# A change to a kernel

A Trainium2 kernel in raw Bass for eight cores. Each change is traced through the code before it is run; then its result is given, and at the end why.

## The inputs

From the reference program:

~~~python
kernel_name = 'mk_hybrid_d1_jaxref_r4_8f8ef9'
~~~

The reference program's inputs, by name, type and shape, before any split over the cores:

~~~text
L0_attn_a_x: float32 [8, 1024, 256]
L0_attn_a_wq: float32 [256, 256]
L0_attn_a_wk: float32 [256, 256]
L0_attn_a_wv: float32 [256, 256]
L0_attn_a_wo: float32 [256, 256]
L0_attn_a_wg1: float32 [256, 128]
L0_attn_a_wg2: float32 [128, 256]
L0_attn_a_norm_w: float32 [256]
L0_attn_b_Wq: float32 [256, 256]
L0_attn_b_bq: float32 [256]
L0_attn_b_Wk: float32 [256, 256]
L0_attn_b_bk: float32 [256]
L0_attn_b_Wv: float32 [256, 256]
L0_attn_b_bv: float32 [256]
L0_attn_b_Wo: float32 [256, 256]
L0_attn_b_bo: float32 [256]
L0_ffn_w_gate: float32 [704, 256]
L0_ffn_w_up: float32 [704, 256]
L0_ffn_w_down: float32 [256, 704]
~~~

## The kernel

This version passes the check below. Parts that the changes do not touch are left out, as marked.

~~~python
import numpy as np
from contextlib import ExitStack
import concourse.bass as bass
from concourse import mybir
F32 = mybir.dt.float32
BF16 = mybir.dt.bfloat16
I32 = mybir.dt.int32
ALU = mybir.AluOpType
ACT = mybir.ActivationFunctionType
AX = mybir.AxisListType
P = 128
D = 256
KD = D // P
INNER = 704
# ... lines 15 to 21 left out
class Sems:
    def __init__(self, nc, ctx, prefix):
        self.nc, self.ctx, self.prefix, self.made = nc, ctx, prefix, {}
    def __getitem__(self, name):
        if name not in self.made:
            self.made[name] = self.ctx.enter_context(self.nc.semaphore(f"{self.prefix}_{name}"))
# ... lines 28 to 36 left out
        self.name, self.made, self.n, self.data = name, made, n, data
# ... lines 38 to 44 left out
        self.nc, self.done, self.q = nc, done, q
# ... lines 46 to 113 left out
FFN_SEMS = ("stats", "moments", "rstd", "xn", "x_amax", "x_scale", "x_recip", "x_inv", "x_normed", "x_power", "x_magic", "x_rounded", "xq", "var_eps", "x_shifted", "x", "silu", "up", "h", "h_amax", "h_scale", "h_recip", "h_inv", "h_normed", "x_turned", "h_power", "h_magic", "h_rounded", "hq", "down", "h_turned", "h_shifted", "xqT", "gate", "hqT")
class Front:
    READY = 2
    def __init__(self, nc, ctx, tag, mem, buffers):
        self.nc, self.x, self.minus_half = nc, mem["x"], mem["minus_half"]
        self.done, self.b = Sems(nc, ctx, tag), buffers
        self.x_rows = Quantiser(nc, self.done, Quantised(
            name="x", made="xn", n=D // FP4_BLOCK, data=buffers["xn"], scale=buffers["scale"], inv=buffers["inv"],
            magic=buffers["magic"], out=buffers["xq"]))
    def statistics(self, dve, j):
        p, done = j % 2, self.done
# ... lines 125 to 130 left out
        p, done, rstd = j % 2, self.done, self.b["rstd"]
# ... lines 132 to 137 left out
    def normalise(self, dve, j):
        p, done = j % 2, self.done
        dve.wait_ge(done["rstd"], j + 1)
        if j >= 2:
            dve.wait_ge(done["xq"], j - 1)
        self.nc.vector.tensor_scalar(self.b["xn"][:, p, :], self.x[:, j, :], self.b["mv"][:, p, 0:1],
                                     self.b["rstd"][:, p, :], ALU.subtract, ALU.mult).then_inc(done["xn"], 1)
def front_buffers(sb):
    return {"stats": sb("stats", [P, 2, 6]), "mv": sb("mv", [P, 2, 2]), "rstd": sb("rstd", [P, 2, 1]),
            "xn": sb("xn", [P, 2, D]), "scale": sb("scale", [P, 2, D // FP4_BLOCK]),
            "inv": sb("inv", [P, 2, D // FP4_BLOCK]), "magic": sb("magic", [P, 2, D]), "xq": sb("xq", [P, 2, D])}
# ... lines 149 to 155 stand in the diff
    HALF = INNER // 2
    x = mem["x"]
    with ExitStack() as ctx:
        done = front.done
        def sb(name, shape, dt=F32):
            return ctx.enter_context(nc.sbuf_tensor(f"{tag}_{name}", shape, dt))
        def ps(name, shape, dt=F32):
            return ctx.enter_context(nc.psum_tensor(f"{tag}_{name}", shape, dt))
        def there(j):
            return 0 <= j < tiles
# ... lines 166 to 172 stand in the diff
        hinv = sb("hinv", [P, 2, HB])
# ... lines 174 to 183 stand in the diff
            return ap.rearrange("p (a n) -> p a n", a=2)
        X = front.x_rows
        H = Quantiser(nc, done, Quantised(name="h", made="h", n=HB, data=h, scale=hscale, inv=hinv, magic=hmagic,
                                          out=hq))
        LEFT, RIGHT = slice(0, 4 * P), slice(4 * P, INNER)
        def in_parts(j):
            return not attention and j == tiles - 1
        def ahead(j):
            return front.READY <= j < tiles
        if attention:
            proj = Projection(sb, ps, done, attention)
            proj.free_banks = [ap[:, a, :] for ap in (gate_ps, up_ps) for a in range(2)]
            last_slot, tail_end = TAIL_SLOT, tiles + ROWS_LAG
        else:
            proj, last_slot, tail_end = None, tiles + 2, tiles + 2
        if proj:
            unit_banks = [hT_ps[:, 0:4, :].rearrange("p n t -> p (n t)"), hT_ps[:, 4:8, :].rearrange("p n t -> p (n t)"),
                          shared_ps[:, :, :].rearrange("p a n -> p (a n)"), proj.misc[:, :], up_ps[:, 0, :],
                          up_ps[:, 1, :]]
        @block.sync
        def _(sp):
            if proj:
                sp.wait_ge(done["x_turned"], 1)
                sp.wait_ge(done["xqT"], 1)
                sp.wait_ge(done["stats"], front.READY + 1)
                sp.wait_ge(done["var_eps"], front.READY + 1)
                old.clear(sp)
                sp.sem_inc(attention["cleared"], 1)
            for n, (to, source) in enumerate(stores):
                sp.wait_ge(done["x"], tiles * (n + 1) // len(stores))
                sp.dma_start(to, source).then_inc(stored, 16)
            if stores:
                sp.wait_ge(stored, 16 * len(stores))
        @block.vector
        def _(dve):
            V = nc.vector
            def gated(j, p):
                dve.wait_ge(done["silu"], j + 1)
                dve.wait_ge(done["up"], j + 1)
# ... lines 223 to 268 left out
            def slot(t, p):
                if proj and t == 2:
                    dve.wait_ge(attention["cleared"], 1)
# ... lines 272 to 303 left out
            def first_maxima(units):
                for u in units:
                    ph, i, hh, half = UNITS[u]
                    dve.wait_ge(attention["done"]["unit"], u + 1)
                    V.tensor_reduce(attention["maxes"][:, ph, hh, i % HALF_TILES, half:half + 1],
                                    unit_banks[u % len(unit_banks)][:, 0:unit_keys(i, half)[0]], AX.X,
                                    ALU.max).then_inc(attention["done"]["unit_max"], 1)
# ... lines 311 to 336 left out
        def _(pool):
# ... lines 338 to 368 left out
            def slot(t, p):
                if proj and t == 2:
                    pool.wait_ge(attention["cleared"], 1)
# ... lines 372 to 395 left out
        def _(act):
            A = nc.scalar.activation
            def project_turned(c):
# ... lines 399 to 401 left out
                A(proj.xnT[:, :, :], proj.bank_turned(c, "x")[:, 0:KD, :], ACT.Copy).then_inc(done["p_xnT"], 1)
            def project_qk_out(c):
# ... lines 404 to 406 left out
                A(proj.qk[:, c % 2, :], proj.bank(c, "qk"), ACT.Copy).then_inc(done["p_qk_out"], 1)
            def project_v_out(c):
                act.wait_ge(done["p_v_mm"], c + 1)
                A(attention["V"][:, c, 0:HEADS_B * VW].rearrange("p (h n) -> p h n", n=VW)[:, :, 0:DH],
                  proj.by_head(proj.bank(c, "v")[:, 0:D]), ACT.Copy).then_inc(done["p_v_out"], 1)
# ... lines 412 to 414 left out
            def project_first_part(c):
# ... lines 416 to 418 left out
                for a in range(2):
                    last = A(proj.copies(c, a, 0), copied(proj.whole(c, a), a, 0), ACT.Copy)
                last.then_inc(done["p_part0"], 1)
            def project_second_part(c):
                act.wait_ge(done["p_rest"], c + 1)
                for a in range(2):
                    last = A(proj.copies(c, a, 1), copied(proj.left(a), a, 1), ACT.Copy)
                last.then_inc(done["p_part1"], 1)
            def project_rows_out(t, n):
# ... lines 428 to 431 left out
                A(proj.rows_of(c, n), proj.rows_bank(c, n), ACT.Copy).then_inc(done["p_rows_s"], 1)
            def slot(t, p):
                if proj and t == 2:
                    act.wait_ge(attention["cleared"], 1)
                if there(t + 1):
                    act.wait_ge(done["gate"], t + 2)
                    if t + 1 >= 2:
                        act.wait_ge(done["h"], t)
                    A(halves(silu[:, 1 - p, :]), gate_ps[:, :, 0:HALF], ACT.Silu).then_inc(done["silu"], 1)
                project_rows_out(t, 0)
                turned_first = proj and t == tiles
                if proj and there(t - PARTS_LAG) and not turned_first:
                    project_first_part(t - PARTS_LAG)
                if in_parts(t - 1):
                    act.wait_ge(done["h_turned_left"], 1)
                    act.wait_ge(done["down"], t - 2)
                    A(hqT[:, 1 - p, 0:4, :], hT_ps[:, 0:4, :], ACT.Copy).then_inc(done["hqT_left"], 1)
                    act.wait_ge(done["h_turned"], t)
                    A(hqT[:, 1 - p, 4, :], hT_ps[:, 4, :], ACT.Copy)
                    A(hqT[0:tail, 1 - p, 5, :], hT_ps[0:tail, 5, :], ACT.Copy).then_inc(done["hqT"], 1)
                elif there(t - 1):
                    act.wait_ge(done["h_turned"], t)
                    if t - 1 >= 2:
                        act.wait_ge(done["down"], t - 2)
# ... lines 456 to 462 stand in the diff
                    A(xqT[:, p, :, :], xT_ps, ACT.Copy).then_inc(done["xqT"], 1)
                if turned_first:
                    project_turned(t - MATMUL_LAG)
                    project_first_part(t - PARTS_LAG)
                project_rows_out(t, 1)
# ... lines 468 to 488 left out
            enter(act)
            in_slots(slot, front.READY - 4, last_slot)
            in_slots(tail_slot, last_slot, tail_end)
        @block.tensor
        def _(pe):
            def project(out, wT, p, a):
                for k in range(KD):
                    last = nc.tensor.matmul(out[:, a, 0:HALF], xqT[:, p, k, :],
# ... lines 497 to 499 left out
            def project_turn_rows(t, n):
# ... lines 501 to 507 left out
                else:
                    pe.wait_ge(done["silu"], tiles)
                a, first = n // 2, n % 2 * HEADS_ROWS
                for e in range(HEADS_ROWS):
                    last = nc.tensor.transpose(proj.rows_bank(c, n)[:, e, :], proj.parts[
                        :, c % 2, a, first + e, :, :].rearrange("p s d -> p (s d)"), mem["ident_b"][:, :])
                last.then_inc(done["p_rows_turned"], 1)
            def project_qk(c):
# ... lines 516 to 518 left out
                for k in range(KD):
                    nc.tensor.matmul(proj.bank(c, "qk"), proj.xnT[:, k, :], proj.w["qkv"][:, k, 0:2 * D],
                                     start=k == 0, stop=False)
                nc.tensor.matmul(proj.bank(c, "qk"), mem["ones_rows"][:, :], proj.w["bias"][:, 0:2 * D],
                                 start=False, stop=True).then_inc(done["p_qk_mm"], 1)
            def project_v(c):
                pe.wait_ge(done["p_v_out"] if proj.alone(c) else done["p_qk_out"], c + (not proj.alone(c)))
                for k in range(KD):
                    nc.tensor.matmul(proj.bank(c, "v")[:, 0:D], proj.xnT[:, k, :],
                                     proj.w["qkv"][:, k, 2 * D:3 * D], start=k == 0, stop=False)
                nc.tensor.matmul(proj.bank(c, "v")[:, 0:D], mem["ones_rows"][:, :], proj.w["bias"][:, 2 * D:3 * D],
                                 start=False, stop=True).then_inc(done["p_v_mm"], 1)
            def project_turn_x(c):
# ... lines 532 to 536 left out
                if proj.alone(c):
                    pe.wait_ge(done["silu"], tiles)
                    pe.wait_ge(done["h"], tiles)
                for k in range(KD):
                    last = nc.tensor.transpose(proj.bank_turned(c, "x")[:, k, :], proj.xn[:, c % 2, k * P:(k + 1) * P],
                                               ident[:, :])
                last.then_inc(done["p_x_turned"], 1)
# ... lines 544 to 550 stand in the diff
                    for a in range(2):
                        last = project(gate_ps, wgT, 1 - p, a)
                    last.then_inc(done["gate"], 1)
                    if t + 1 >= 1:
                        pe.wait_ge(done["h"], t + 1)
                    project(up_ps, wuT, 1 - p, 0)
                project_turn_rows(t, 0)
                if there(t - 1):
# ... lines 559 to 563 left out
                        pe.wait_ge(done["hqT"], t - 1)
                    for k in range(HK):
                        if in_parts(t - 1) and k == 4:
                            last.then_inc(done["h_turned_left"], 1)
                            pe.wait_ge(done["hq"], t)
                        rows = tail if k == HK - 1 else P
# ... lines 570 to 576 stand in the diff
                    if there(t - 2):
                        pe.wait_ge(done["x"], t - 1)
                    for k in range(KD):
                        last = nc.tensor.transpose(xT_ps[:, k, :], xq[:, p, k * P:(k + 1) * P],
                                                   ident[:, :])
                    last.then_inc(done["x_turned"], 1)
# ... lines 583 to 585 left out
                if there(t + 1):
                    project(up_ps, wuT, 1 - p, 1).then_inc(done["up"], 1)
# ... lines 588 to 590 left out
                if there(t - 1):
# ... lines 592 to 595 left out
                    pe.wait_ge(done["xqT"], min(t + 3, tiles))
# ... lines 597 to 608 left out
            def first_unit(u):
                ph, i, hh, half = UNITS[u]
                keys, masked = unit_keys(i, half)
                if u == 0:
                    pe.wait_ge(attention["filled"], 2 * 16)
                    pe.wait_ge(done["p_rows_v"], proj.emptied(HALF_TILES - 1, 2))
                    pe.wait_ge(done["p_rows_s"], ROW_GROUPS * 2)
                if u < len(unit_banks):
                    name = ("hqT", "hqT", "x", "p_xnT", "p_qk_out", "p_v_out")[u]
                    pe.wait_ge(done[name], tiles)
                else:
                    pe.wait_ge(attention["done"]["unit_max"], u - len(unit_banks) + 1)
                bank, h = unit_banks[u % len(unit_banks)], PHASES[ph][1] * GROUP + hh
                nc.tensor.matmul(bank[:, 0:keys], attention["QT"][:, 0, h, i * P:(i + 1) * P],
                                 attention["KT"][:, h, 0:keys], start=True, stop=False)
                nc.tensor.matmul(bank[:, keys - P:keys], mem["ident_b"][:, :], proj.w["mask_q"][:, :], start=False,
                                 stop=True).then_inc(attention["done"]["unit"], 1)
# ... lines 626 to 640 left out
BATCH, CHUNKS = 1, 8
CORES = 8
HEADS_A = 2
# ... lines 644 to 685 left out
def gla_phase(nc, block, done, mem, tag, tiles, w, loads, lent, held, attention, front):
    x = mem["x"]
    H2 = HEADS_A * P
    with ExitStack() as ctx:
        def sb(name, shape, dt=F32):
            return ctx.enter_context(nc.sbuf_tensor(f"{tag}_{name}", shape, dt))
        def ps(name, shape, dt=F32):
            return ctx.enter_context(nc.psum_tensor(f"{tag}_{name}", shape, dt))
        def there(j):
            return 0 <= j < tiles
        def hands_on(j):
            return j < tiles - 1
        ident, ident_b, minus_half = mem["ident"], mem["ident_b"], mem["minus_half"]
# ... lines 699 to 712 left out
        gate = sb("gate", [P, DEEP, D])
# ... lines 714 to 722 left out
        att = sb("att", [P, DEEP, HEADS_A, P])
# ... lines 724 to 775 left out
        def direct_blocks(i):
            L = LEVELS[i]
            at = (LEVELS[i] - LEVELS[DIRECT[0]]) * HEADS_A
            bank = score_ps[:, 1, at:at + HEADS_A * L].rearrange("p (h n) -> p h n", h=HEADS_A)
# ... lines 780 to 789 left out
        def _(sp):
# ... lines 791 to 798 left out
            for n, (name, order) in enumerate((("KT", "p h t -> p (h t)"), ("QT", "p a h t -> p (a h t)"))):
                if name == "QT":
                    sp.wait_ge(done["w_turned"], len(groups))
                sp.dma_start(attention[name][ROWS:P].rearrange(order).bitcast(F32),
                             loads["fills"][n]).then_inc(attention["filled"], 16)
        @block.vector
        def _(dve):
# ... lines 806 to 852 left out
            def query_level(j, p, i):
# ... lines 854 to 858 left out
                L = LEVELS[i - 1]
# ... lines 860 to 864 left out
            def take_diagonal(j, p):
# ... lines 866 to 870 left out
                V.tensor_tensor(att[:, p, :, :], diag_ps, eye2[:, :, :], ALU.mult).then_inc(done["att_diag"], 1)
            def take_level(j, p, i):
                L = LEVELS[i]
# ... lines 874 to 876 left out
                dve.wait_ge(done["att_diag" if i == 0 else "att%d" % (i - 1)], j + 1)
                V.copy_predicated(halves(att[:, p, :, :].rearrange("p h n -> p (h n)"), L)[:, :, 1, :],
                                  mask[:, i, :, :].rearrange("p h (b l) -> p (h b) l", l=L),
                                  level_ps(i).rearrange("p h (b l) -> p (h b) l", l=L)
                                  ).then_inc(done["att%d" % i], 1)
            def gate_output(j, p):
                dve.wait_ge(done["o_sum"], j + 1)
                dve.wait_ge(done["gate"], j + 1)
# ... lines 885 to 892 left out
            def split_bias():
                rows, to = loads["bias"], attention["w"]["bias"]
                dve.wait_ge(*loads["att"])
# ... lines 896 to 934 left out
            def weights_powers(n):
# ... lines 936 to 938 left out
                c, _, size = piece(n)
# ... lines 940 to 947 left out
            def weights(t, stage):
# ... lines 949 to 1028 left out
            dve.wait_ge(loads["ident"], 16)
            for hd in range(HEADS_A):
                V.tensor_copy(eye2[:, hd, :], ident[:, :]).then_inc(done["eye"], 1)
# ... lines 1032 to 1037 left out
        def _(pool):
            G = nc.gpsimd
            def constants():
# ... lines 1041 to 1045 left out
                G.memset(mem["ones_rows"][:], 1.0).then_inc(done["made"], 1)
# ... lines 1047 to 1049 left out
                pool.wait_ge(loads["ident"], 16)
                G.tensor_copy(ident_b[:], ident[:]).then_inc(done["made"], 1)
# ... lines 1052 to 1062 left out
            def key_level(j, p, i):
                L = LEVELS[i - 1]
# ... lines 1065 to 1093 left out
            def fill_values():
                G.memset(attention["V"][:], 0.0).then_inc(done["v_filled"], 1)
# ... lines 1096 to 1146 left out
        def _(act):
            A = nc.scalar.activation
            def keys_out(j, p):
# ... lines 1150 to 1153 left out
                A(ksT[:, p, :], ksT_ps, ACT.Copy).then_inc(done["kT"], 1)
            def normalise(j, p):
                act.wait_ge(done["rstd"], j + 1)
                if j >= DEEP:
                    act.wait_ge(done["x_turned"], j - DEEP + 1)
# ... lines 1159 to 1164 left out
            def weights_roundings(n):
# ... lines 1166 to 1171 left out
                A(magic, magic, ACT.Copy, bias=ROUND, scale=ROUND).then_inc(done["w_magic"], 1)
            def normed_out(j, p):
                act.wait_ge(done["x_turned"], j + 1)
                if j >= DEEP:
                    act.wait_ge(done["vg"], j - DEEP + 1)
                A(xnT[:, p, :, :], xT_ps, ACT.Copy).then_inc(done["xnT"], 1)
            def gates(j, p):
# ... lines 1179 to 1191 left out
                A(f[:, p, :], kk[:, p, :], ACT.Copy, bias=1.0, scale=-1.0).then_inc(done["f"], 1)
# ... lines 1193 to 1201 left out
                A(flip[:, p, :], flip[:, p, :], ACT.Copy, bias=1.0, scale=-2.0).then_inc(done["flip"], 1)
            def values_out(j, p):
# ... lines 1204 to 1207 left out
                A(g1[:, p, :], g1_ps, ACT.Copy).then_inc(done["g1"], 1)
                A(v[:, p, :], v_ps, ACT.Copy).then_inc(done["v"], 1)
                act.wait_ge(done["v"], j + 1)
                A(vb[:, p, :], v[:, p, :], ACT.Copy).then_inc(done["vb"], 1)
            def output_gate(j, p):
# ... lines 1213 to 1215 left out
                A(gate[:, p, :], g2_ps, ACT.Sigmoid).then_inc(done["gate"], 1)
# ... lines 1217 to 1232 left out
            def output_added(j):
                act.wait_ge(done["out"], j + 1)
                A(x[:, j, :], out_ps, ACT.Copy).then_inc(done["x"], 1)
# ... lines 1236 to 1243 left out
            def next_state(j):
# ... lines 1245 to 1247 left out
                A(state_s[:, 0, :, :], u_ps[:, 1, :, :], ACT.Copy).then_inc(done["state"], 1)
            def take_direct(j, p, i):
                L = LEVELS[i]
# ... lines 1251 to 1253 left out
                last.then_inc(done["att%d" % i], 1)
# ... lines 1255 to 1305 left out
        def _(pe):
            mm = nc.tensor.matmul
            def turn_x(j, p):
                pe.wait_ge(done["xn"], j + 1)
                if j == 0:
                    pe.wait_ge(loads["ident"], 16)
# ... lines 1312 to 1315 left out
                last.then_inc(done["x_turned"], 1)
            def diagonal(j, p):
# ... lines 1318 to 1320 left out
                pe.wait_ge(done["gate"], j + 1)
# ... lines 1322 to 1326 left out
            def scores(j, p, i):
                L = LEVELS[i]
                if i == LATE:
                    if j >= 1:
                        pe.wait_ge(done["att%d" % (NL - 1)], j)
                elif i == 0:
                    if j >= 1:
                        pe.wait_ge(done["att%d" % (LATE - 1)], j)
                else:
                    pe.wait_ge(done["att%d" % (i - 1)], j + 1)
# ... lines 1337 to 1364 left out
            def outputs(j, p):
                pe.wait_ge(done["qs%d" % NL], j + 1)
                pe.wait_ge(done["att%d" % (NL - 1)], j + 1)
# ... lines 1368 to 1413 left out
            def project_gate(j, p):
                pe.wait_ge(done["v"], j + 1)
                mm(g2_ps, g1[:, p, :], w["g2"][:, :], start=True, stop=True).then_inc(done["g2"], 1)
            def turn_output(j, p):
                pe.wait_ge(done["on"], j + 1)
                for k in range(KD):
                    last = nc.tensor.transpose(oT_ps[:, k, :], o[:, p, k * P:(k + 1) * P], ident[:, :])
                last.then_inc(done["o_turned"], 1)
            def project_output(j, p):
                pe.wait_ge(done["oT"], j + 1)
                pe.wait_ge(done["xnT"], min(j + 5, tiles))
                for k in range(KD):
                    mm(out_ps, oT[:, p, k, :], w["o"][:, k, :], start=k == 0, stop=False)
                mm(out_ps, ident[:, :], x[:, j, :], start=False, stop=True).then_inc(done["out"], 1)
            def turn_weights(n):
                if n == 0:
                    pe.wait_ge(done["w_quantised"], WEIGHT_PIECES)
                    pe.wait_ge(done["q0"], tiles)
                if n == 1:
                    pe.wait_ge(done["gate"], tiles)
# ... lines 1434 to 1486 left out
HEADS_B, DH = 16, 16
TILES_B = 8
SEQ = TILES_B * P
HALF_TILES = TILES_B // 2
# ... lines 1491 to 1497 left out
GROUP = 4
GROUPS = HEADS_B // GROUP
QHALF = 512
# ... lines 1501 to 1511 left out
SCORE_RING, UNIT_RING = 3, 3
PHASES = [(qh, g) for qh in range(2) for g in range(GROUPS)]
# ... lines 1514 to 1519 left out
UNITS = [(ph,) + u for ph in range(len(PHASES)) for u in phase_units(ph)]
# ... lines 1521 to 1575 left out
class Projection:
    def __init__(self, sb, ps, done, attention):
        self.w, self.done = attention["w"], done
# ... lines 1579 to 1589 left out
        self.misc = ps("p_misc", [P, 512])
# ... lines 1591 to 1594 left out
    def bank(self, c, use):
        if self.alone(c) and use != "x":
            return self.free_banks[2] if use == "qk" else self.free_banks[3][:, 0:D]
        return self.misc[:, :] if use == "qk" else self.misc[:, 0:D]
    def bank_turned(self, c, use):
        return self.bank(c, use).rearrange("p (n t) -> p n t", t=P)
# ... lines 1601 to 1625 left out
    def rows_bank(self, c, n):
        return self.free_banks[n % 2][0:ROWS, :].bitcast(BF16).rearrange("p (h t) -> p h t", t=P)
    def rows_of(self, c, n):
        a, first = n // 2, n % 2 * HEADS_ROWS
        heads = slice(first, first + HEADS_ROWS)
        if a == 0:
# ... lines 1632 to 1638 stand in the diff
        def sb(name, shape, dt=F32):
            return ctx.enter_context(nc.sbuf_tensor(f"{tag}_{name}", shape, dt))
        def ps(name, shape, dt=F32):
            return ctx.enter_context(nc.psum_tensor(f"{tag}_{name}", shape, dt))
        ident, ident_b = mem["ident"], mem["ident_b"]
        NMAX = GROUP * HALF_TILES
        maxes = attention["maxes"]
        minus_max = sb("minus_max", [P, NMAX])
        max_parts = sb("max_parts", [P, 2, NMAX], BF16)
        max_rows = sb("max_rows", [2 * NMAX, P], BF16)
        PT = sb("PT", [P, 2, GROUP, QHALF])
        OT = sb("OT", [P, QHALF])
# ... lines 1651 to 1666 stand in the diff
        @block.sync
        def _(sp):
            enter(sp)
            for ph, (qh, g) in enumerate(PHASES):
                sp.wait_ge(done["max_rows"], ph + 1)
                sp.dma_start(QT[ROWS:ROWS + 2, qh, g * GROUP:(g + 1) * GROUP, :].rearrange(
                    "s h (i q) -> s (h i) q", q=P), max_rows[:, :]).then_inc(done["max_in"], 16)
        @block.vector
        def _(dve):
            VE = nc.vector
            def max_units(units):
                for u in units:
                    ph, i, hh, half = UNITS[u]
                    dve.wait_ge(done["unit"], u + 1)
                    VE.tensor_reduce(maxes[:, ph, hh, i % HALF_TILES, half:half + 1],
                                     MX[:, u % UNIT_RING, 0:unit_keys(i, half)[0]], AX.X,
                                     ALU.max).then_inc(done["unit_max"], 1)
            def max_end(ph):
                dve.wait_ge(done["unit_max"], UNITS_END[ph])
# ... lines 1686 to 1696 left out
            def divide_half(ph):
                qh, g = PHASES[ph]
                dve.wait_ge(done["OT_turned"], ph + 1)
                turned = misc[:, :].rearrange("p (i h n) -> p i h n", i=4, h=GROUP)
                VE.reciprocal(recip[:, :, :], turned[:, :, :, DH]).then_inc(done["recip"], 1)
                dve.wait_ge(done["recip"], ph + 1)
                VE.tensor_tensor(
# ... lines 1704 to 1706 left out
                    ALU.mult).then_inc(done["att"], 1)
            def add_output(c):
                if c == 0:
                    dve.wait_ge(done["biased"], TILES_B)
# ... lines 1711 to 1740 left out
        def _(pool):
# ... lines 1742 to 1747 left out
            for j in range(front.READY):
                front.x_rows.round_all(pool, j)
        @block.scalar
        def _(act):
            A = nc.scalar.activation
            def take_half(ph):
# ... lines 1754 to 1756 left out
                A(OT[:, :], OT_ps[:, :], ACT.Copy).then_inc(done["OT"], 1)
            def rows_out(ph):
# ... lines 1759 to 1761 left out
                A(max_rows[:, :], misc_max, ACT.Copy).then_inc(done["max_rows"], 1)
            def turned_out(c):
# ... lines 1764 to 1766 left out
                A(attT[:, c % 2, :, :], turn_bank(c)[:, 0:D].rearrange("p (k t) -> p k t", t=P),
                  ACT.Copy).then_inc(done["attT"], 1)
            enter(act)
            rows_out(0)
            for m, (ph, s) in enumerate(STEPS):
                cs = first_query(m)
                for hh in range(GROUP):
# ... lines 1774 to 1777 left out
                        act.wait_ge(done["weighted"], m - 1)
                    A(PT[:, m % 2, hh, cs:QHALF], ST[:, (GROUP * m + hh) % SCORE_RING, cs:QHALF],
                      ACT.Exp, scale=SCALE_B).then_inc(done["exp"], 1)
                if m in MAX_STEPS[1:]:
                    rows_out(MAX_STEPS.index(m, 1))
# ... lines 1783 to 1788 stand in the diff
        def _(pe):
            mm = nc.tensor.matmul
            def max_unit(u):
                ph, i, hh, half = UNITS[u]
                keys, masked = unit_keys(i, half)
                at, k_first = i % HALF_TILES * P, half * QHALF
                if u >= UNIT_RING:
                    pe.wait_ge(done["unit_max"], u - UNIT_RING + 1)
                h = PHASES[ph][1] * GROUP + hh
                last = mm(MX[:, u % UNIT_RING, 0:keys], QT[:, PHASES[ph][0], h, at:at + P],
                          KT[:, h, k_first:k_first + keys], start=True, stop=not masked)
                if masked:
                    last = mm(MX[:, u % UNIT_RING, keys - P:keys], ident_b[:, :], w["mask_q"][:, :],
# ... lines 1802 to 1812 left out
            def scores(m, hh):
# ... lines 1814 to 1819 left out
                if n >= SCORE_RING:
                    pe.wait_ge(done["exp"], n - SCORE_RING + 1)
# ... lines 1822 to 1829 left out
            def weigh(m):
# ... lines 1831 to 1836 left out
                for hh in range(GROUP):
                    at = (g * GROUP + hh) * VW
                    last = mm(OT_ps[hh * 32:(hh + 1) * 32, cs:QHALF], V[:, kt, at:at + VCOLS],
                              PT[:, m % 2, hh, cs:QHALF], start=kt == 0, stop=kt == HALF_TILES * (qh + 1) - 1)
                last.then_inc(done["weighted"], 1)
            def turn_half(ph):
                pe.wait_ge(done["OT"], ph + 1)
                wait_misc("finish", ph)
                for i in range(4):
                    last = nc.tensor.transpose(misc_turned[:, i, :], OT[:, i * P:(i + 1) * P], ident[:, :])
                last.then_inc(done["OT_turned"], 1)
            def turn_output(c):
                pe.wait_ge(done["att"], GROUPS * (c // HALF_TILES + 1))
                if c < HALF_TILES:
                    wait_misc("turn", c)
                elif c < HALF_TILES + 2:
                    pe.wait_ge(done["unit_max"], len(UNITS))
                else:
                    pe.wait_ge(done["attT"], c - 1)
                for k in range(KD):
                    last = nc.tensor.transpose(turn_bank(c)[:, k * P:(k + 1) * P], att[:, c, k * P:(k + 1) * P],
                                               ident[:, :])
                last.then_inc(done["att_turned"], 1)
            def project_output(c):
                if c < HALF_TILES:
                    wait_misc("out", c)
                else:
                    pe.wait_ge(done["exp"], GROUP * len(STEPS))
                    pe.wait_ge(done["attT"], c + 1)
                    if c >= HALF_TILES + 2:
                        pe.wait_ge(done["x_sum"], c - 1)
                for k in range(KD):
# ... lines 1869 to 1874 stand in the diff
                max_unit(u)
            for hh in range(GROUP):
                scores(0, hh)
            for m, (ph, s) in enumerate(STEPS):
                units = list(step_units(m))
                def next_unit():
                    if units:
                        max_unit(units.pop(0))
                for hh in range(SCORE_RING):
# ... lines 1884 to 1888 left out
                if m in OUT_STEPS:
                    turn_output(OUT_STEPS.index(m))
                if m - 1 in OUT_STEPS:
                    project_output(OUT_STEPS.index(m - 1))
                weigh(m)
                if s == 0 and ph > 0:
                    turn_half(ph - 1)
                for hh in range(SCORE_RING, GROUP):
                    next_unit()
                    if m + 1 < len(STEPS):
# ... lines 1899 to 1910 stand in the diff
    with ExitStack() as ctx:
        def sb(name, shape, dt=F32):
            return ctx.enter_context(nc.sbuf_tensor(name, shape, dt))
        def sem(name):
            return ctx.enter_context(nc.semaphore(name))
        x = sb("x_all", [P, BATCH * CHUNKS, D])
        mem = {"x": x, "ident": sb("ident", [P, P]), "ident_b": sb("ident_b", [P, P], BF16),
               "minus_half": sb("minus_half", [P, 1]), "ones_rows": sb("ones_rows", [3, P], BF16)}
        ffn_shapes = (("wgT", (P, KD, INNER)), ("wuT", (P, KD, INNER)), ("wdT", (P, HK, D)))
        ffn_w = [sb(n, list(s)) for n, s in ffn_shapes]
        x_loaded, ident_loaded = {j: sem("x_loaded%d" % j) for j in (0, 2)}, sem("ident_loaded")
        rows_loaded = {n: sem("rows_loaded_" + n) for n in ("gate", "up", "down")}
        gla_loaded = {use: sem("gla_loaded_" + use) for use in ("qk", "vg", "out")}
        att_loaded, masks_loaded, stored = sem("att_loaded"), sem("masks_loaded"), sem("stored")
# ... lines 1925 to 1930 left out
        att_w = {"qkv": wt("qkv", [P, KD, 3 * D]), "bias": wt("bias", [3, 3 * D], BF16),
                 "cos": wt("cos", [P, TILES_B, DH]), "sin": wt("sin", [P, TILES_B, DH]),
                 "wo": wt("wo", [P, KD, D]), "bo": wt("bo", [P, D]),
                 "mask_q": wt("mask_q", [P, P], BF16), "mask_k": wt("mask_k", [P, P], BF16)}
        attention = {"w": att_w, "QT": sb("att_QT", [P, 2, HEADS_B, QHALF], BF16),
                     "KT": sb("att_KT", [P, HEADS_B, SEQ], BF16),
                     "V": sb("att_V", [P, TILES_B, (HEADS_B - 1) * VW + VCOLS]),
                     "filled": sem("att_filled"), "cleared": sem("gla_cleared")}
        fronts = front_buffers(lambda name, shape: sb("front_" + name, shape))
        front1 = Front(nc, ctx, "ffn1", mem, fronts)
        front1.done.reserve(FFN_SEMS)
        block = ctx.enter_context(nc.Block())
        gla_sems = ctx.enter_context(ExitStack())
        gla_done = Sems(nc, gla_sems, "gla")
        def gla_over(engine):
            engine.wait_ge(gla_done["w_turned"], len(weight_groups(ffn_w)))
            engine.wait_ge(gla_done["x"], BATCH * CHUNKS)
            engine.wait_ge(front1.done["xq"], front1.READY)
            engine.wait_ge(front1.done["x_rounded"], front1.READY)
            engine.wait_ge(att_loaded, 16 * len(att_loads))
        with ExitStack() as first_half:
            def early(name, shape):
                return first_half.enter_context(nc.sbuf_tensor(name, list(shape), F32))
# ... lines 1954 to 1972 left out
            first = [(mem["ident"][:], consts["ident"], ident_loaded), (x[:, 0:2, :], by_tile[:, 0:2, :], x_loaded[0])]
            first += [(dst, src, gla_loaded[use]) for dst, src, use in gla_loads[0:5]]
            weight_rows = []
            for t, (n, m) in enumerate((("gate", f["gate"]), ("up", f["up"]))):
                weight_rows += [(rows[:, t * HK * D:(t * HK + HK - 1) * D].rearrange("p (r k) -> p r k", k=D),
                                 m[0:full, :].rearrange("(r p) k -> p r k", p=P), rows_loaded[n]),
                                (rows[0:tail, (t * HK + HK - 1) * D:(t + 1) * HK * D], m[full:INNER, :], rows_loaded[n])]
            weight_rows += [(rows[:, 2 * HK * D:].rearrange("p (r k) -> p r k", k=INNER), by_rows(f["down"]),
                             rows_loaded["down"])]
            weight_rows.insert(4, (x[:, 2:BATCH * CHUNKS, :], by_tile[:, 2:BATCH * CHUNKS, :], x_loaded[2]))
# ... lines 1983 to 1985 left out
            rows_of_piece = {0: (rows_loaded["gate"], 32), HK * D // WEIGHT_PIECE: (rows_loaded["up"], 32),
                             2 * HK * D // WEIGHT_PIECE: (rows_loaded["down"], 16)}
            loads = {"bias": bias, "att": (att_loaded, 16 * len(att_loads)), "masks": masks_loaded, "score_masks": masks,
                     "later_counts": [(att_loaded, 16 * len(att_loads))], "x": x_loaded, "rows": rows_of_piece,
                     "gla": gla_loaded, "ident": ident_loaded,
# ... lines 1991 to 1995 left out
            gla_phase(nc, block, gla_done, mem, "gla", BATCH * CHUNKS, w, loads, lent, ffn_w, attention, front1)
        gla_sems.close()
        att_done = Sems(nc, ctx, "att")
        attention["done"] = att_done
        attention["maxes"] = sb("att_maxes", [P, len(PHASES), GROUP, HALF_TILES, 2])
        ffn_phase(nc, block, mem, "ffn1", CHUNKS, ffn_w, front1, gla_over, attention, gla_done)
        front2 = Front(nc, ctx, "ffn2", mem, fronts)
        def ffn1_over(engine):
            d = front1.done
            engine.wait_ge(d["p_rows_turned"], ROW_GROUPS * TILES_B)
            engine.wait_ge(d["p_rows_v"], ROWS_BY_VECTOR)
            engine.wait_ge(d["p_rows_s"], ROW_GROUPS * TILES_B - ROWS_BY_VECTOR)
            engine.wait_ge(d["p_sinq"], TILES_B)
            engine.wait_ge(attention["filled"], 2 * 16)
        def attention_over(engine):
            engine.wait_ge(att_done["out"], TILES_B)
# ... lines 2012 to 2020 stand in the diff
    inv_freq = (1.0 / 10000.0 ** (np.arange(0, DH, 2, dtype=np.float32) / DH)).astype(np.float32)
    angle = (np.arange(SEQ, dtype=np.float32)[:, None] * inv_freq).astype(np.float32).astype(np.float64)
    cos, sin = np.cos(angle), np.sin(angle)
    by_tile = lambda t: np.ascontiguousarray(
        t.reshape(TILES_B, P, DH).transpose(1, 0, 2).astype(np.float32))
    row, col = np.arange(P)[:, None], np.arange(P // 2)
    levels = np.stack([(row >= 2 * L * (col // L)) & (row < 2 * L * (col // L) + L) for L in LEVELS], axis=1)
    return {
        "ident": eye,
# ... lines 2030 to 2063 left out
~~~

## The check

Each version is built for the chip and then run in the instruction-level simulator with its race detector on. The run must end, and the outputs must be finite and agree with the reference within bounds. A version can fail by a data race, a semaphore race, a deadlock, NaN or inf, wrong values, a read of memory that it has not written, or a refusal by the build. The simulator fills memory that was never written with NaN and refuses most reads of bytes that still belong to an earlier tile.

## Change 1, to the kernel above

~~~diff
--- before.py
+++ after.py
@@ -149,7 +149,8 @@
 def in_slots(slot, first, end, unroll=2):
     for t in range(first, end):
         slot(t, t % unroll)
-def ffn_phase(nc, block, mem, tag, tiles, weights, front, enter, attention=None, old=None, stores=(), stored=None):
+def ffn_phase(nc, block, mem, tag, tiles, weights, front, enter, attention=None, old=None, stores=(), stored=None,
+              begun=None):
     HB = INNER // FP4_BLOCK
     HK = -(-INNER // P)
     tail = INNER - (HK - 1) * P
@@ -166,7 +167,7 @@
         ident, minus_half = mem["ident"], mem["minus_half"]
         wgT, wuT, wdT = weights
         xq = front.b["xq"]
-        xqT = sb("xqT", [P, 2, KD, P])
+        xqT = begun["xqT"] if begun else sb("xqT", [P, 2, KD, P])
         silu = sb("silu", [P, 2, INNER])
         h = sb("h", [P, 2, INNER])
         hscale = sb("hscale", [P, 2, HB])
@@ -174,10 +175,15 @@
         hmagic = sb("hmagic", [P, 2, INNER])
         hq = sb("hq", [P, 2, INNER])
         hqT = sb("hqT", [P, 2, HK, P])
-        gate_ps = ps("gate_ps", [P, 2, 512])
-        up_ps = ps("up_ps", [P, 2, 512])
-        hT_ps = ps("hT_ps", [P, 8, P])
-        shared_ps = ps("shared_ps", [P, 2, D])
+        if begun:
+            gate_ps, up_ps = begun["banks"][:, 0:2, :], begun["banks"][:, 2:4, :]
+            shared_ps = begun["banks"][:, 4, :].rearrange("p (a n) -> p a n", a=2)
+            hT_ps = ps("hT_ps", [P, 8, P])
+        else:
+            gate_ps = ps("gate_ps", [P, 2, 512])
+            up_ps = ps("up_ps", [P, 2, 512])
+            hT_ps = ps("hT_ps", [P, 8, P])
+            shared_ps = ps("shared_ps", [P, 2, D])
         xT_ps = shared_ps[:, 0, :].rearrange("p (k n) -> p k n", k=KD)
         down_ps = shared_ps[:, 1, :]
         def halves(ap):
@@ -456,7 +462,7 @@
                     A(hqT[:, 1 - p, 0:HK - 1, :], hT_ps[:, 0:HK - 1, :], ACT.Copy)
                     A(hqT[0:tail, 1 - p, HK - 1, :], hT_ps[0:tail, HK - 1, :],
                       ACT.Copy).then_inc(done["hqT"], 1)
-                if there(t + 2):
+                if there(t + 2) and not (begun and t == -2):
                     act.wait_ge(done["x_turned"], t + 3)
                     if t + 2 >= 2:
                         act.wait_ge(done["up"], t + 1)
@@ -544,7 +550,7 @@
             def slot(t, p):
                 if proj and t == 2:
                     pe.wait_ge(attention["cleared"], 1)
-                if there(t + 1):
+                if there(t + 1) and not (begun and t == -1):
                     pe.wait_ge(done["xqT"], t + 2)
                     if t + 1 >= 1:
                         pe.wait_ge(done["silu"], t + 1)
@@ -570,7 +576,7 @@
                         last = nc.tensor.transpose(hT_ps[0:rows, k, :],
                                                    hq[:, 1 - p, k * P:k * P + rows], ident[:, :])
                     last.then_inc(done["h_turned"], 1)
-                if there(t + 2):
+                if there(t + 2) and not (begun and t == -2):
                     pe.wait_ge(done["xq"], t + 3)
                     if t + 2 >= 1:
                         pe.wait_ge(done["xqT"], t + 2)
@@ -1632,7 +1638,7 @@
             at = c % HALF_TILES * P
             return self.rows[0][0:ROWS, c // HALF_TILES, heads, at:at + P]
         return self.rows[1][0:ROWS, heads, c * P:(c + 1) * P]
-def attention_phase(nc, block, done, mem, tag, attention, front, enter):
+def attention_phase(nc, block, done, mem, tag, attention, front, enter, begun):
     x = mem["x"]
     w, QT, KT, V = (attention[n] for n in ("w", "QT", "KT", "V"))
     with ExitStack() as ctx:
@@ -1651,16 +1657,19 @@
         recip = sb("recip", [P, 4, GROUP])
         att = sb("att", [P, TILES_B, D])
         attT = sb("attT", [P, 2, KD, P])
-        ST = ps("ST", [P, SCORE_RING, 512])
-        MX = ps("MX", [P, UNIT_RING, 512])
+        ST = begun["banks"][:, 0:SCORE_RING, :]
+        MX = begun["banks"][:, SCORE_RING:SCORE_RING + UNIT_RING, :]
         OT_ps = ps("OT_ps", [P, 512])
         misc = ps("misc", [P, 512])
         misc_turned = misc[:, :].rearrange("p (n t) -> p n t", t=P)
         misc_max = misc[0:2 * NMAX, 0:P // 2].bitcast(BF16)
         def turn_bank(c):
-            return misc[:, :] if c < HALF_TILES else MX[:, c % 2, :]
+            return misc[:, :] if c < HALF_TILES or c % 2 else MX[:, 2, :]
         def out_bank(c):
-            return misc[:, 0:D] if c < HALF_TILES else ST[:, c % 2, 0:D]
+            if c < HALF_TILES:
+                return misc[:, 0:D]
+            return MX[:, 0, 0:D] if c % 2 else OT_ps[:, 0:D]
+        next_xT = MX[:, 1, 0:D].rearrange("p (k n) -> p k n", k=KD)
         def first_query(m):
             ph, kt = STEPS[m]
             return max(0, kt * P - PHASES[ph][0] * QHALF)
@@ -1783,6 +1792,8 @@
                 if m in OUT_STEPS:
                     turned_out(OUT_STEPS.index(m))
             take_half(len(PHASES) - 1)
+            act.wait_ge(front.done["x_turned"], 1)
+            A(begun["xqT"][:, 0, :, :], next_xT, ACT.Copy).then_inc(front.done["xqT"], 1)
             for c in range(HALF_TILES, TILES_B):
                 turned_out(c)
         @block.tensor
@@ -1869,6 +1880,18 @@
                     last = mm(out_bank(c), attT[:, c % 2, k, :], w["wo"][:, k, :], start=k == 0,
                               stop=k == KD - 1)
                 last.then_inc(done["out"], 1)
+            def next_turn_x():
+                pe.wait_ge(front.done["xq"], 1)
+                pe.wait_ge(done["unit_max"], len(UNITS))
+                for k in range(KD):
+                    last = nc.tensor.transpose(next_xT[:, k, :], front.b["xq"][:, 0, k * P:(k + 1) * P], ident[:, :])
+                last.then_inc(front.done["x_turned"], 1)
+            def next_project(weight, bank, a):
+                half = INNER // 2
+                for k in range(KD):
+                    last = mm(ST[:, bank, 0:half], begun["xqT"][:, 0, k, :],
+                              begun[weight][:, k, a * half:(a + 1) * half], start=k == 0, stop=k == KD - 1)
+                return last
             enter(pe)
             turn_maxima(0)
             for u in range(UNITS_END[0], EARLY_UNITS):
@@ -1899,12 +1922,18 @@
                         scores(m + 1, hh)
                 while units:
                     next_unit()
+            next_turn_x()
             turn_half(len(PHASES) - 1)
+            pe.wait_ge(front.done["xqT"], 1)
+            next_project("gate", 0, 0)
             turn_output(HALF_TILES)
+            turn_output(HALF_TILES + 1)
+            next_project("gate", 1, 1).then_inc(front.done["gate"], 1)
             for c in range(HALF_TILES, TILES_B):
-                if c + 1 < TILES_B:
-                    turn_output(c + 1)
                 project_output(c)
+                if c + 2 < TILES_B:
+                    turn_output(c + 2)
+            next_project("up", 2, 0)
 def hybrid_block(nc, x_in, out, a, b, f, consts):
     HK = -(-INNER // P)
     tail = INNER - (HK - 1) * P
@@ -2012,9 +2041,11 @@
             engine.wait_ge(att_done["attT"], TILES_B)
             engine.wait_ge(att_done["x_sum"], TILES_B)
             engine.wait_ge(att_done["biased"], TILES_B)
-        attention_phase(nc, block, att_done, mem, "att", attention, front2, ffn1_over)
+        begun = {"banks": ctx.enter_context(nc.psum_tensor("banks", [P, SCORE_RING + UNIT_RING, 512], F32)),
+                 "xqT": sb("ffn2_xqT", [P, 2, KD, P]), "gate": ffn_w[0], "up": ffn_w[1]}
+        attention_phase(nc, block, att_done, mem, "att", attention, front2, ffn1_over, begun)
         ffn_phase(nc, block, mem, "ffn2", CHUNKS, ffn_w, front2, attention_over, None, None,
-                  [(out[c * P:(c + 1) * P, :], x[:, c, :]) for c in range(CHUNKS)], stored)
+                  [(out[c * P:(c + 1) * P, :], x[:, c, :]) for c in range(CHUNKS)], stored, begun)
 def shape_constants():
     eye = np.eye(P, dtype=np.float32)
     after = np.triu(np.ones((P, P), np.float32), 1) * MASKED
~~~

### Trace

1. Hunks in order.
   - `in_slots`/`ffn_phase`: new argument `begun`.
   - `xqT` comes from `begun` if given. `gate_ps`, `up_ps` and `shared_ps` become views of `begun["banks"]` banks 0-1, 2-3 and 4. `hT_ps` stays a tensor of its own.
   - Act slot: the tile 0 `xqT` copy at t=-2 is skipped.
   - PE slot: tile 0's gate and first up half at t=-1 are skipped, and so is the tile 0 turn at t=-2.
   - `attention_phase`: `ST` is banks 0-2 and `MX` is banks 3-5. `turn_bank`, `out_bank` and `next_xT` are redefined.
   - Act tail: adds a copy of `next_xT` to `xqT[:,0]`, which increments `xqT`.
   - PE: adds `next_turn_x` and `next_project`, with a new tail order.
   - `hybrid_block`: allocates `banks` and `ffn2_xqT` and passes `begun`.

2. Space. PSUM during attention holds 6 banks in `banks`, plus `OT_ps` and `misc`, which makes 8. During ffn2 it holds 6 plus `hT_ps` (8·128·4 = 4 KiB, 2 banks), again 8. ffn1's PSUM tensors belong to its own ExitStack, closed before `banks` is made. In SBUF, `ffn2_xqT` takes 2 KiB through attention. Attention's printed tensors come to about 29 KiB: PT 16, att 8, OT 2, attT 2 and small ones. With xqT that is about 31 KiB. ffn1 holds 2 + 4·5.5 + 6 KiB plus small ones, about 31 KiB, and the projection's buffers on top, such as `proj.qk` indexed `[:, c % 2, :]`. The growth therefore stays under an existing peak.

3. Do the bank roles agree across the phases?
   - `next_xT = MX[:, 1, 0:D]` is bank 4, columns 0-255; ffn2's `xT_ps` is bank 4, first half.
   - `next_project("gate", 0, 0)` and `("gate", 1, 1)` write ST banks 0 and 1, which are `gate_ps[:,0]` and `gate_ps[:,1]`.
   - `("up", 2, 0)` writes bank 2, which is `up_ps[:,0]`.
   - Bank 3 is `up_ps[:,1]`, still written in ffn2.

   Each output is 128 x 352 fp32, 1408 bytes, inside one bank, and goes from PE to PSUM. The operands are in SBUF.

4. Is `next_turn_x` ordered after the old readers of bank 4? `pe.wait_ge(done["unit_max"], len(UNITS))` means every `tensor_reduce` over MX has finished. Its input is covered by `pe.wait_ge(front.done["xq"], 1)`. DVE may reuse `xq[:,0]` only for tile 2, in ffn2.

5. Can that `xq` wait form a cycle? `next_turn_x` precedes `turn_half(7)` on PE, and DVE's `divide_half(7)` waits for `OT_turned` 8. If DVE issued tile 0's statistics and normalisation only after `divide_half(7)`, PE and DVE would wait for ever. Tile 0 needs `add_output(0)`, whose `project_output(0)` runs inside the step loop, so an early place exists. DVE's order is in lines 1711 to 1740, which are left out, and the diff leaves them alone. The printed lines show no cycle; this remains an open risk.

6. Act side: after `take_half(7)` Act waits for `x_turned` 1. PE issues `next_turn_x` without needing `OT` 8, then `turn_half(7)` waits for `OT` 8, which `take_half` supplies earlier on Act. Then PE waits for `xqT` 1. The chain is linear.

7. Are the exps that read ST banks 0-2 finished before gate writes bank 0? `take_half(7)` copies OT_ps, built by `weigh`, and `weigh` reads the PT that the exps write. The `weigh` waits (1831 to 1836) are left out. Independently, PE waits for `xqT` 1, attached to an Act instruction placed after every exp. The Trainium skill's PSUM page states that ScalarE's queue is strict FIFO, so this increment follows the exps. Bank 2 is written last, after `project_output(4)` has waited for `exp` = GROUP·len(STEPS).

8. Tail by hand on PE: turn 4 (bank 5), turn 5 (misc), gate half 1, project 4 (OT_ps), turn 6 (bank 5), project 5 (bank 3), turn 7 (misc), project 6 (OT_ps), project 7 (bank 3). The former order was turn 4, 5, project 4, turn 6, project 5, and so on; only the gate is inserted.
   - Turn 4: `att` ≥ 8 and all `unit_max`, so bank 5 is free.
   - Turn 5 into misc: misc's last user was `turn_half(7)`, read by `divide_half(7)`, whose second operation increments `att` to 8. Ordered.
   - Turn 6: `attT` ≥ 5, so `turned_out(4)` has read bank 5. Turn 7: `attT` ≥ 6, so misc has been read.

9. Output banks. Project 4 overwrites OT_ps: its reader is `take_half(7)`, and PE waited for `OT` 8 in `turn_half`. Project 5 takes bank 3, freed by `unit_max` in turn 4. Project 6 waits for `x_sum` ≥ 5, project 7 for `x_sum` ≥ 6, so tiles 4 and 5 have been added. The lines of `add_output` that read the bank are left out; the old two-bank alternation relied on the same counts. Concurrent pairs, such as DVE on OT_ps with PE on bank 3 or Act on misc with PE on OT_ps, use different banks.

10. Semaphore counts carried into ffn2: `x_turned` 1, `xqT` 1, `gate` 1.
    - t=-2: both skipped blocks concern tile 0, and PE's gate block has `there(-1)` false.
    - t=-1: PE skips gate 0, then turns tile 1 after `xq` ≥ 2 and `xqT` ≥ 1, making `x_turned` 2. Act waits for `x_turned` 2 and writes `xqT[:,1]`, making `xqT` 2. Act's silu waits for `gate` ≥ 1, already met.
    - PE at t=-1 still runs `project(up_ps, wuT, 1 - p, 1)` with p=1, so `xqT[:,0]` into bank 3, and increments `up` to 1.
    - t=0: gate waits for `xqT` 2, `silu` 1. Act overwrites `xqT[:,0]` after `up` ≥ 1.

    The removed block's wait on `xqT` 1 is replaced by PE's own in attention. No increment is doubled.

11. Is up half 0, with no increment of its own, visible to DVE? DVE waits for `up` 1 on a later PE matmul. The Trainium skill's TensorE page states that matmuls complete in program order, so it covers bank 2 as well.

12. Does bank 3 hold a pending attention read when ffn2 writes it? `attention_over` waits for `x_sum` ≥ TILES_B, so tile 7's sum has been taken.

13. Does Act's early write to the new `xqT` bytes meet ffn1 leftovers? The Act stream runs `enter(act)` with `ffn1_over` first. That waits for `p_rows_turned` at its total, which PE reaches after its ffn1 projections. The write at the end of attention follows many later exchanges too. Weights `ffn_w[0]` and `[1]` were filled for ffn1 and stay allocated.

14. Forecast. Banks, counts and buffer reuse all close, as far as the printed lines show. The riskiest new access is gate into ST bank 0, closed by `pe.wait_ge(front.done["xqT"], 1)` behind the exps on Act. The chief remaining danger is a hang from the `xq` wait before `turn_half(7)`, depending on unseen DVE order. A pass is expected.

Verdict before the run: it passes the check (chance of passing: 77 in 100).

### Result

The version passed the check. It also gave the right result on a Trainium2 chip.

## Why change 1 passed

A near version read memory that it had not written, or went out of bounds:

~~~text
RuntimeError: Attempt to read data for psum tensor ffn2_gate_ps (id: 17) accessed memory that's potentially conflicting with
  - att_ST (line 1647, 
~~~

From that version to this one:

~~~diff
--- before.py
+++ after.py
@@ -176,10 +176,11 @@
         hq = sb("hq", [P, 2, INNER])
         hqT = sb("hqT", [P, 2, HK, P])
-        gate_ps = ps("gate_ps", [P, 2, 512])
-        up_ps = ps("up_ps", [P, 2, 512])
         if begun:
-            shared_ps, _ = ps("shared_ps", [P, 2, D]), ps("unused", [P, 512])
+            gate_ps, up_ps = begun["banks"][:, 0:2, :], begun["banks"][:, 2:4, :]
+            shared_ps = begun["banks"][:, 4, :].rearrange("p (a n) -> p a n", a=2)
             hT_ps = ps("hT_ps", [P, 8, P])
         else:
+            gate_ps = ps("gate_ps", [P, 2, 512])
+            up_ps = ps("up_ps", [P, 2, 512])
             hT_ps = ps("hT_ps", [P, 8, P])
             shared_ps = ps("shared_ps", [P, 2, D])
@@ -1657,6 +1658,6 @@
         att = sb("att", [P, TILES_B, D])
         attT = sb("attT", [P, 2, KD, P])
-        ST = ps("ST", [P, SCORE_RING, 512])
-        MX = ps("MX", [P, UNIT_RING, 512])
+        ST = begun["banks"][:, 0:SCORE_RING, :]
+        MX = begun["banks"][:, SCORE_RING:SCORE_RING + UNIT_RING, :]
         OT_ps = ps("OT_ps", [P, 512])
         misc = ps("misc", [P, 512])
@@ -2041,5 +2042,6 @@
             engine.wait_ge(att_done["x_sum"], TILES_B)
             engine.wait_ge(att_done["biased"], TILES_B)
-        begun = {"xqT": sb("ffn2_xqT", [P, 2, KD, P]), "gate": ffn_w[0], "up": ffn_w[1]}
+        begun = {"banks": ctx.enter_context(nc.psum_tensor("banks", [P, SCORE_RING + UNIT_RING, 512], F32)),
+                 "xqT": sb("ffn2_xqT", [P, 2, KD, P]), "gate": ffn_w[0], "up": ffn_w[1]}
         attention_phase(nc, block, att_done, mem, "att", attention, front2, ffn1_over, begun)
         ffn_phase(nc, block, mem, "ffn2", CHUNKS, ffn_w, front2, attention_over, None, None,
~~~

The change carries PSUM data across the boundary between attention and the second feed-forward phase. Gate tile 0 goes to `ST[:, 0]` and `ST[:, 1]`, and the first up half to `ST[:, 2]`, all written during attention and read in ffn2. It could most easily have broken on ownership: ffn2 must read those bytes through the tensor that attention wrote.

Here `"banks": ctx.enter_context(nc.psum_tensor("banks", ...))` makes one tensor in the outer `ctx`. `ST = begun["banks"][:, 0:SCORE_RING, :]` and `gate_ps, up_ps = begun["banks"][:, 0:2, :], begun["banks"][:, 2:4, :]` are views of it. Bank indices agree, and the tensor outlives both phases.

The near version still made `ps("ST", ...)` in attention's ExitStack and a fresh `ps("gate_ps", ...)` in ffn2. Its message says a read of `ffn2_gate_ps` accessed memory potentially conflicting with `att_ST`: the bytes belonged to the earlier tensor. The checker's rule, which "The check" above states and the message shows, is that most reads of bytes still belonging to an earlier tile are refused. Ordering does not cure that. The likely read is the SiLU of tile 0, since ffn2 skips writing that tile's gate.

Order is kept by `pe.wait_ge(front.done["xqT"], 1)`, behind the exps on ScalarE's in-order queue, and by PE's wait for all of `unit_max`.

The trace in hindsight. Steps 1 and 3 decided it, with step 2's count of 8 banks: the same bank of one tensor is written in attention and read in ffn2. The trace chose the exp-to-gate order as its riskiest access; that order is real, but the near version failed on tensor ownership, which step 3 covered only as bank numbers.

Step 7 holds: `next_project("up", 2, 0)` follows the whole loop, in which `project_output(c)` waits on `exp` for every c from 4 to 7, so for c = 4 too. Step 8's "only the gate is inserted" is too narrow: that first up half is added after the loop as well, as step 7 says. Its order of turns and projections is right.

Steps 5, 7 and 9 rested on left-out lines: the vector order, the `weigh` waits and the reads in `add_output`. The pass settles the hang doubt of step 5 in the simulator, and the chip run ended with the right result.

To carry over. When one phase starts work whose PSUM results a later phase reads, check that both phases address the same tensor, allocated in a scope that outlives both, as well as the same banks and semaphore counts.
